# A change to a kernel

A Trainium2 kernel in raw Bass. Each change is traced through the code before it is run; then its result is given, and at the end why.

## The inputs

From the reference program:

~~~python
kernel_name = 'mk_conv_preact_d2_conv_nchw512_f8c2ad'
~~~

The reference program's inputs, by name, type and shape:

~~~text
x: float32 [16, 512, 64, 64]
L0_conv_bases: float32 [1, 512, 64]
L1_conv_dw_w: float32 [512, 1, 3, 3]
L1_conv_dw_b: float32 [512]
L1_conv_bn1_g: float32 [512]
L1_conv_bn1_b: float32 [512]
L1_conv_bn1_m: float32 [512]
L1_conv_bn1_v: float32 [512]
L1_conv_pw_w: float32 [512, 512, 1, 1]
L1_conv_pw_b: float32 [512]
L1_conv_bn2_g: float32 [512]
L1_conv_bn2_b: float32 [512]
L1_conv_bn2_m: float32 [512]
L1_conv_bn2_v: float32 [512]
~~~

## The kernel

This version passes the check below. Parts that the changes do not touch are left out, as marked.

~~~python
# ... lines 1 to 4 stand in the diff
F16 = mybir.dt.float16
ALU = mybir.AluOpType
ACT = mybir.ActivationFunctionType
AX = mybir.AxisListType
P = 128
GROUP = 16
STAGES = 3
EPS_NORM = 1e-6
EPS_GN = 1e-5
EPS_BN = 1e-5
DW_THRESH = 4.0
PW_THRESH = 0.001
BASE_SCALE = 2.0 ** 10
ATTN_SCALE = 2.0 ** 14
PW_SCALE = 2.0 ** 6
# ... lines 20 to 25 stand in the diff
    B, C, HH, WW = x.shape
    K = bases.shape[2]
    N = HH * WW
    T = C // P
    NT = N // P
    GRP = MM // K
    NG = NT // GRP
    NC = N // MM
    NR = HH // ROWS
    CH = ROWS * WW
    LOP = N // 4
# ... lines 37 to 43 stand in the diff
    xv = x.rearrange("b (t p) h w -> b t p (h w)", p=P)
    ov = out.rearrange("b (t p) h w -> b t p (h w)", p=P)
    w_dram = nc.dram_tensor("pw_split", [P, T * 2 * C], F16, kind="Internal").ap()
    with ExitStack() as ctx:
        def sb(name, shape, dt):
            return ctx.enter_context(nc.sbuf_tensor(name, shape, dt))
        step_of = {}
        def sem(name, per, unit=1):
            s = ctx.enter_context(nc.semaphore(name))
            step_of[s] = (per, unit)
            return s
        def nth(s, batch, k):
            per, unit = step_of[s]
            return batch * (per * unit) + k * unit
# ... lines 58 to 60 left out
        featT = pix[:].rearrange("p (i s c) -> p i s c", s=2, c=C)
        hid = pix[:].rearrange("p (j t s m) -> p j t s m", t=T, s=2, m=MM)
        stage = sb("stage", [P, N], F32)
# ... lines 64 to 67 left out
        a_hl = att16[:, 0:N].rearrange("p (i s k) -> p i s k", s=2, k=K)
# ... lines 69 to 71 left out
        res = [pad[:, 0:N], att[:, :]]
# ... lines 73 to 76 left out
        work = sb("work", [P, 4, MM], F32)
        logit = [work[:, i, :].rearrange("p (i k) -> p i k", k=K) for i in range(2)]
        attn = [work[:, 2 + i, :].rearrange("p (i k) -> p i k", k=K) for i in range(2)]
        h32 = [work[:, 2 * i:2 * i + 2, :] for i in range(2)]
        bT = sb("bT", [P, 2, C], F16)
        b_hl = sb("b_hl", [P, T, 2, K], F16)
        b0_hl = sb("b0_hl", [P, T, 2, K], F16)
        ident = sb("ident", [P, P], F32)
        ident16 = sb("ident16", [P, P], F16)
# ... lines 86 to 103 stand in the diff
        c1 = sb("c1", [P, T], F32)
        i2 = sb("i2", [P, T], F32)
        c2 = sb("c2", [P, T], F32)
        banks = ctx.enter_context(nc.psum_tensor("banks", [P, 8, MM], F32))
        lg_ps = [banks[:, g, :].rearrange("p (i k) -> p i k", k=K) for g in range(4)]
        dw_ps = [banks[:, 2 * i:2 * i + 2, :].rearrange("p a (h w) -> p (a h) w", w=WW) for i in range(2)]
# ... lines 110 to 114 left out
        sum_ps = banks[:, 7, 0:1]
        st_ps = banks[:, 7, 0:2]
        sd_ps = banks[:, 7, 2:3]
# ... lines 118 to 138 left out
        a_lov = sem("a_lov", T)
        a_lop = sem("a_lop", T)
# ... lines 141 to 147 left out
        sub_ok = sem("sub_ok", STAGES * NG)
        exp_ok = sem("exp_ok", STAGES * NG)
        att_ok = sem("att_ok", STAGES * NG)
        ahi_ok = sem("ahi_ok", STAGES * NG)
        alo_ok = sem("alo_ok", STAGES * NG)
        max_ok = sem("max_ok", STAGES * NG)
# ... lines 154 to 159 stand in the diff
        n2_ok = sem("n2_ok", STAGES)
        rt_ok = sem("rt_ok", STAGES)
        base_ok = sem("base_ok", STAGES)
        bt_ok = sem("bt_ok", STAGES - 1)
        bhi_ok = sem("bhi_ok", STAGES)
# ... lines 165 to 171 stand in the diff
        c_gm = sem("c_gm", T)
        c_nmg = sem("c_nmg", T)
        c_sq = sem("c_sq", T)
        c_gv = sem("c_gv", T)
        c_var = sem("c_var", T)
        c_pow = sem("c_pow", T)
        c_nb = sem("c_nb", T)
        brd_ok = sem("brd_ok", 1)
        wl_in = sem("wl_in", 1, 16)
        diag_ok = sem("diag_ok", T)
# ... lines 182 to 188 stand in the diff
        hmax_ok = sem("hmax_ok", T)
        mask1_ok = sem("mask1_ok", T)
# ... lines 191 to 202 stand in the diff
            def load_x(batch, t):
                if t in (1, 2):
                    sp.wait_ge(a_lov, nth(a_lov, batch, t))
                    sp.wait_ge(a_lop, nth(a_lop, batch, t))
                sp.dma_start(x_st[t], xv[bass.ds(batch, 1), t].rearrange("a p n -> (a p) n")).then_inc(
# ... lines 208 to 219 stand in the diff
                    sp.wait_ge(x1_ok, nth(x1_ok, b, T * NC))
                    load_x(b + 1, 0)
                for u in range(T):
                    sp.wait_ge(y_ok, nth(y_ok, b, u + 1))
                    sp.dma_start(ov[bass.ds(b, 1), u].rearrange("a p n -> (a p) n"),
                                 res[u % 2]).then_inc(y_out[u % 2], 16)
# ... lines 226 to 248 left out
        def _(pool):
# ... lines 250 to 256 left out
            def body(b, last):
                pow_a(b, T - 1)
                lo_a(b, T - 1)
                for s in range(STAGES):
                    for g in range(NG):
                        n = s * NG + g
                        pool.wait_ge(ahi_ok, nth(ahi_ok, b, n + 1))
                        pool.tensor_tensor(a_hl[:, g * GRP:(g + 1) * GRP, 1, :], attn[g % 2],
                                                     a_hl[:, g * GRP:(g + 1) * GRP, 0, :], ALU.subtract).then_inc(alo_ok, 1)
                    pool.wait_ge(n2_ok, nth(n2_ok, b, s + 1))
                    pool.tensor_tensor(rt, n2, half_c, ALU.pow).then_inc(rt_ok, 1)
                pool.wait_ge(a_lov, nth(a_lov, b, T))
                pool.sem_inc(gate, 1)
# ... lines 270 to 282 stand in the diff
                if not last:
                    for t in range(T - 1):
                        pow_a(b + 1, t)
                        lo_a(b + 1, t)
            pool.memset(ident[:], 0.0)
# ... lines 288 to 294 stand in the diff
            pool.memset(mhalf_c, -0.5).then_inc(setup_p, 1)
            pool.wait_ge(setup_p, 1)
# ... lines 297 to 325 left out
        def _(act):
            def hi_a(batch, t, b_free):
                act.wait_ge(a_norm, nth(a_norm, batch, t + 1))
                if b_free is not None:
                    act.wait_ge(y_ok, nth(y_ok, b_free, t + 1))
                act.activation(feat16[:, t, 0, :], x_st[t], ACT.Identity).then_inc(a_hi, 1)
# ... lines 332 to 348 stand in the diff
                for k in range(PE_TAPS):
                    ins = act.activation(diag[:, t % 2, k, :], ident[:], ACT.Identity, scale=taps[:, t, k:k + 1])
# ... lines 351 to 362 stand in the diff
                act.wait_ge(pw_ok, nth(pw_ok, b, n + 1))
                if j == 0:
                    if u >= 2:
# ... lines 366 to 387 stand in the diff
                            act.wait_ge(sub_ok, nth(sub_ok, b, n + 1))
                            act.activation(logit[g % 2], logit[g % 2], ACT.Exp, scale=1.0 / BASE_SCALE).then_inc(exp_ok, 1)
                        if g >= 1:
                            n = s * NG + g - 1
                            act.wait_ge(att_ok, nth(att_ok, b, n + 1))
                            if g == 1 and s > 0:
                                act.wait_ge(up_ok, nth(up_ok, b, s))
                            act.activation(a_hl[:, (g - 1) * GRP:g * GRP, 0, :], attn[(g - 1) % 2],
                                                     ACT.Identity).then_inc(ahi_ok, 1)
                    if s == STAGES - 1:
                        for g in range(NG):
                            act.wait_ge(tra_ok, nth(tra_ok, b, g + 1))
                            act.activation(aT[:, g * GRP:(g + 1) * GRP, :],
# ... lines 401 to 407 stand in the diff
                    act.activation(upd, up_ps, ACT.Square, accum_out=n2).then_inc(n2_ok, 1)
                    if s < STAGES - 1:
                        act.wait_ge(bt_ok, nth(bt_ok, b, s + 1))
                        act.activation(b_hl[:, :, 0, :], up_t, ACT.Identity).then_inc(bhi_ok, 1)
                    else:
                        act.wait_ge(base_ok, nth(base_ok, b, s + 1))
                        act.activation(bT[:, 0, :], base, ACT.Identity).then_inc(bhi_ok, 1)
                squares(b, 0)
                act.wait_ge(blo_ok, nth(blo_ok, b, STAGES))
# ... lines 417 to 428 stand in the diff
                        image(b, t + 1, 1)
                    hidden(b, t, 3)
# ... lines 431 to 442 stand in the diff
                for h in range(1):
                    act.wait_ge(setup_t, 3 + t)
# ... lines 445 to 450 stand in the diff
        @block.vector
        def _(dve):
            def stats_a(batch, t):
                if t < T - 1:
                    dve.wait_ge(x_in, nth(x_in, batch, t + 1))
                else:
                    dve.wait_ge(x3_in, nth(x3_in, batch, 1))
                for j in range(NC):
                    ins = dve.bn_stats(bn_s[:, j, :], x_st[t][:, j * MM:(j + 1) * MM])
                ins.then_inc(bns_ok, 1)
                dve.wait_ge(bns_ok, nth(bns_ok, batch, t + 1))
                dve.sem_inc(gate, 1)
                dve.bn_aggr(mv, bn_s[:].rearrange("p j s -> p (j s)")).then_inc(a_stat, 1)
            def spread_a(batch, t):
                dve.wait_ge(a_gm, nth(a_gm, batch, t + 1))
                dve.tensor_copy(gm, st_ps).then_inc(gmc_ok, 1)
                dve.wait_ge(gmc_ok, nth(gmc_ok, batch, t + 1))
                dve.tensor_tensor(dev, mv[:, 0:1], gm[:, 0:1], ALU.subtract).then_inc(dif_ok, 1)
                dve.wait_ge(dif_ok, nth(dif_ok, batch, t + 1))
                dve.tensor_tensor(dev, dev, dev, ALU.mult).then_inc(a_dev, 1)
            def scale_a(batch, t):
                dve.wait_ge(a_gv, nth(a_gv, batch, t + 1))
                dve.tensor_scalar(var_a, sd_ps, gm[:, 1:2], EPS_GN, ALU.add, ALU.add).then_inc(a_var, 1)
                dve.wait_ge(a_pow, nth(a_pow, batch, t + 1))
                dve.scalar_tensor_tensor(nb_a, gm[:, 0:1], -1.0, s_a, ALU.mult, ALU.mult).then_inc(a_nb, 1)
                dve.wait_ge(a_nb, nth(a_nb, batch, t + 1))
                dve.tensor_scalar(x_st[t], x_st[t], s_a, nb_a, ALU.mult, ALU.add).then_inc(a_norm, 1)
            def low_a(batch, t):
                dve.wait_ge(a_hi, nth(a_hi, batch, t + 1))
                dve.tensor_tensor(feat16[:, t, 1, LOP:N], x_st[t][:, LOP:N],
# ... lines 481 to 487 stand in the diff
                if n > 0:
                    dve.wait_ge(sub_ok, nth(sub_ok, b, n))
                dve.tensor_reduce(mx, lg_ps[g], AX.X, ALU.max).then_inc(max_ok, 1)
                dve.wait_ge(max_ok, nth(max_ok, b, n + 1))
                dve.tensor_tensor(logit[g % 2], lg_ps[g],
                                            mx.unsqueeze(2).to_broadcast([P, GRP, K]), ALU.subtract).then_inc(sub_ok, 1)
            def normalise(b, n, g):
                dve.wait_ge(exp_ok, nth(exp_ok, b, n + 1))
                if n > 0:
                    dve.wait_ge(att_ok, nth(att_ok, b, n))
                dve.tensor_reduce(sm, logit[g % 2], AX.X, ALU.add).then_inc(sm_ok, 1)
                dve.wait_ge(sm_ok, nth(sm_ok, b, n + 1))
                dve.reciprocal(ri, sm).then_inc(ri_ok, 1)
# ... lines 501 to 510 stand in the diff
                dve.tensor_tensor(den, den, rt, ALU.add).then_inc(den_ok, 1)
                dve.wait_ge(den_ok, nth(den_ok, b, 3 * s + 2))
                dve.reciprocal(den, den).then_inc(den_ok, 1)
                dve.wait_ge(den_ok, nth(den_ok, b, 3 * s + 3))
                dve.tensor_scalar(base, up_ps, den, BASE_SCALE, ALU.mult, ALU.mult).then_inc(base_ok, 1)
                if s < STAGES - 1:
                    dve.wait_ge(bhi_ok, nth(bhi_ok, b, s + 1))
                    dve.tensor_tensor(b_hl[:, :, 1, :], up_t, b_hl[:, :, 0, :], ALU.subtract).then_inc(blo_ok, 1)
                else:
# ... lines 520 to 541 stand in the diff
                for i, k in enumerate(range(PE_TAPS, 9)):
                    dy, dx = k // 3, k % 3
                    dve.scalar_tensor_tensor(
# ... lines 545 to 587 stand in the diff
                        if g >= 1:
                            normalise(b, s * NG + g - 1, g - 1)
# ... lines 590 to 635 stand in the diff
                ins.then_inc(setup_v, 1)
# ... lines 637 to 639 left out
            step(dve.tensor_scalar(prm[:, V1, :], prm[:, V1, :], EPS_BN, None, ALU.add))
            step(dve.tensor_scalar(prm[:, V2, :], prm[:, V2, :], EPS_BN, None, ALU.add))
# ... lines 642 to 655 left out
            for t in range(T):
# ... lines 657 to 662 left out
                step(dve.tensor_scalar(taps[:, t, :], taps[:, t, :], prm[:, G1, t:t + 1], None, ALU.mult))
            assert n[0] == SETUP_V, n[0]
            dve.tensor_tensor(c1[:], prm[:, DWB, :], prm[:, B1, :], ALU.add)
            dve.tensor_tensor(c2[:], prm[:, PWB, :], prm[:, B2, :], ALU.add)
            dve.tensor_scalar(i2[:], prm[:, G2, :], 1.0 / PW_SCALE, None, ALU.mult).then_inc(setup_v, 1)
            for t in range(T - 1):
# ... lines 669 to 676 stand in the diff
        @block.tensor
        def _(pe):
            mm = nc.tensor.matmul
            def stat_a(batch, t):
                pe.wait_ge(a_stat, nth(a_stat, batch, t + 1))
                mm(st_ps, gavg[:], mv, start=True, stop=True).then_inc(a_gm, 1)
            def spread_a(batch, t):
                pe.wait_ge(a_dev, nth(a_dev, batch, t + 1))
                mm(sd_ps, gavg[:], dev, start=True, stop=True).then_inc(a_gv, 1)
            def logits(bh, g, tiles):
                for i in range(GRP):
                    nt = g * GRP + i
                    px = slice(nt * P, (nt + 1) * P)
                    for t in tiles:
                        for fs, bs in ((0, 0), (0, 1), (1, 0)):
                            ins = mm(lg_ps[g][:, i, :], feat16[:, t, fs, px], bh[:, t, bs, :],
                                     start=(i == 0 and t == 0 and fs + bs == 0),
                                     stop=(t == T - 1 and fs == 1), skip_group_check=True)
                return ins
            def turn_block(b, e):
                if e >= 3:
# ... lines 698 to 704 stand in the diff
                        px = slice((4 * blk + i) * P, (4 * blk + i + 1) * P)
                        ins = nc.tensor.transpose(out_v[:, i, fs, :], feat16[:, t, fs, px], ident16[:])
                ins.then_inc(trx_ok, 1)
            def turn_attn(b, g):
                pe.wait_ge(alo_ok, nth(alo_ok, b, (STAGES - 1) * NG + g + 1))
# ... lines 710 to 712 left out
                for i in range(GRP):
                    ins = nc.tensor.transpose(tr_ps[g % 2][:, i * P:(i + 1) * P],
                                              a_hl[:, g * GRP + i].rearrange("p s k -> p (s k)"), ident16[:])
                ins.then_inc(tra_ok, 1)
            def update(b, s, g):
                for i in range(GRP):
                    nt = g * GRP + i
# ... lines 720 to 727 stand in the diff
            def recon(b, t):
                for j in range(NC):
                    n = t * NC + j
                    if n >= 2:
                        pe.wait_ge(x1_ok, nth(x1_ok, b, n - 1))
                    mm(mm_ps[j % 2], bT[:, 0, t * P:(t + 1) * P], aT[:, 4 * j:4 * j + 4, :],
                       start=True, stop=False)
                    mm(mm_ps[j % 2], bT[0:K, 1, t * P:(t + 1) * P], aT[0:K, 4 * j:4 * j + 4, :],
                                 start=False, stop=True).then_inc(rec_ok, 1)
# ... lines 737 to 750 left out
            def pointwise(b, u, j):
# ... lines 752 to 758 left out
                for t in range(T):
                    if n == 0:
                        pe.wait_ge(w_ok, nth(w_ok, b, t + 1))
                    for ws, hs in ((0, 0), (0, 1), (1, 0)):
                        ins = mm(pw_ps[n % 4], w16[:, t, ws, u * P:(u + 1) * P], hid[:, j, t, hs, :],
                                 start=(t == 0 and ws + hs == 0), stop=(t == T - 1 and ws == 1))
                ins.then_inc(pw_ok, 1)
            def body(b, last):
# ... lines 767 to 792 stand in the diff
                    else:
                        pe.wait_ge(blo_ok, nth(blo_ok, b, s))
                        for g in range(NG):
                            logits(b_hl, g, range(T)).then_inc(lg_ok, 1)
                    for g in range(NG):
                        pe.wait_ge(alo_ok, nth(alo_ok, b, s * NG + g + 1))
                        ins = update(b, s, g)
                    ins.then_inc(up_ok, 1)
# ... lines 801 to 808 stand in the diff
                        pe.wait_ge(n2_ok, nth(n2_ok, b, s + 1))
                        pe.sem_inc(gate, 1)
                        for t in range(T):
                            ins = nc.tensor.transpose(up_t[:, t, :], base[0:K, t * P:(t + 1) * P], ident[0:K, 0:K])
                        ins.then_inc(bt_ok, 1)
                pe.wait_ge(blo_ok, nth(blo_ok, b, STAGES))
# ... lines 815 to 854 stand in the diff
            pe.wait_ge(prm_in, 16 * 11)
            nc.tensor.transpose(banks[:, 7, 0:10 * T], prm_rows, ident[0:10 * T, 0:10 * T]).then_inc(setup_t, 1)
            pe.wait_ge(setup_v, 10)
            for t in range(T):
                ins = mm(up_ps[:, 0:K], onesf, work[:, 2, t * K:(t + 1) * K], start=(t == 0), stop=(t == T - 1))
            ins.then_inc(setup_t, 1)
            pe.wait_ge(w_in, 16)
            for t in range(T):
                for u in range(T):
                    ins = mm(banks[:, t, u * P:(u + 1) * P], stage[:, u * C + t * P:u * C + (t + 1) * P], scaled,
                             start=True, stop=True)
                ins.then_inc(setup_t, 1)
# ... lines 867 to 872 stand in the diff
_INS = ['x', 'L0_conv_bases', 'L1_conv_dw_w', 'L1_conv_dw_b', 'L1_conv_bn1_g', 'L1_conv_bn1_b', 'L1_conv_bn1_m',
        'L1_conv_bn1_v', 'L1_conv_pw_w', 'L1_conv_pw_b', 'L1_conv_bn2_g', 'L1_conv_bn2_b', 'L1_conv_bn2_m',
        'L1_conv_bn2_v']
def kernel(**inputs):
    import numpy as _np
    import concourse.bacc as _bacc
# ... lines 879 to 891 left out
~~~

## The check

Each version is built for the chip and then run in the instruction-level simulator with its race detector on. The run must end, and the outputs must be finite and agree with the reference within bounds. A version can fail by a data race, a semaphore race, a deadlock, NaN or inf, wrong values, a read of memory that it has not written, or a refusal by the build. The simulator fills memory that was never written with NaN and refuses most reads of bytes that still belong to an earlier tile.

## Change 1, to the kernel above

~~~diff
--- before.py
+++ after.py
@@ -1,4 +1,5 @@
 from contextlib import ExitStack
+import numpy as np
 import concourse.bass as bass
 from concourse import mybir
 F32 = mybir.dt.float32
@@ -20,6 +21,8 @@
 PE_TAPS = 4
 ROWS = 16
 MM = 512
+def below(x):
+    return float(np.nextafter(np.float32(x), np.float32(0.0)))
 def conv_preact_block(
     nc, x, bases, dw_w, dw_b, bn1_g, bn1_b, bn1_m, bn1_v, pw_w, pw_b, bn2_g, bn2_b, bn2_m, bn2_v, out,
 ):
@@ -37,7 +40,9 @@
     PW = WW + 2
     DVE_TAPS = 9 - PE_TAPS
     INV_N = 1.0 / N
-    EV_OWNER = ['a' if e < 8 or e % 2 else 'v' for e in range(NT)]
+    BLOCKS = [(i % 2, i // 2) for i in range(NT // 2)] + [(t, i) for t in (2, 3) for i in range(NT // 4)]
+    EARLY = NT // 2
+    EV_OWNER = ['v' if (e in (0, 2, 4) if e < EARLY else e % 2 == 0) else 'a' for e in range(NT)]
     EV_DVE = EV_OWNER.count('v')
     EV_NTH = [EV_OWNER[:e + 1].count(EV_OWNER[e]) for e in range(NT)]
     assert C == 512 and K == 64 and CH == 2 * MM and T == 4
@@ -86,18 +91,22 @@
         fold = sb("fold", [P, P], F32)
         gavg = sb("gavg", [P, P], F32)
         onesf, scaled, prm_rows = pad[:, 0:P], pad[:, P:2 * P], pad[0:10 * T, 2 * P:3 * P]
-        ones16 = sb("ones16", [P, 1], F16)
-        small = sb("small", [P, 96], F32)
+        asum = sb("asum", [P, NG, K], F32)
+        small = sb("small", [P, 140], F32)
         col = lambda i, n=1: small[:, i:i + n]
-        half_c, mhalf_c = col(0), col(1)
+        half_c, mhalf_c, one_c, dwt_c, pwt_c = col(0), col(1), col(10), col(11), col(36)
         bn_s = sb("bn_s", [P, NC, 6], F32)
         mv, dev, gm, var_a, s_a, nb_a = col(2, 2), col(4), col(5, 2), col(7), col(8), col(9)
         mx, sm, ri = col(12, GRP), col(20, GRP), col(28, GRP)
-        s_col, n2, rt, den = col(36), col(37), col(38), col(39)
-        sums, sm1, nmg, sq, var_c, s_c, nb_c = col(40, NC), col(48), col(49), col(50), col(51), col(52), col(53)
-        hmx, hm1 = col(54, NR), col(58)
+        n2, rt, den = col(37), col(38), col(39)
+        sums, sm1, nmg, sq, var_c, s_c, nb_c = (
+            [col(o + i * w, w) for i in range(2)]
+            for o, w in ((96, NC), (112, 1), (114, 1), (116, 1), (118, 1), (120, 1), (122, 1)))
+        hov = [col(40 + i * NR, NR) for i in range(2)]
+        rov = [col(124 + i * NC, NC) for i in range(2)]
+        hm1 = col(58)
         mask1 = col(60, T)
-        rmx, rm1, mask2 = col(64, NR), col(68), col(69)
+        rm1, mask2 = col(68), col(69)
         prm = sb("prm", [P, 10, T], F32)
         DWB, G1, B1, M1, V1, PWB, G2, B2, M2, V2 = range(10)
         taps = sb("taps", [P, T, 9], F32)
@@ -154,6 +163,8 @@
         sm_ok = sem("sm_ok", STAGES * NG)
         ri_ok = sem("ri_ok", STAGES * NG)
         den_ok = sem("den_ok", STAGES * 3)
+        asum_ok = sem("asum_ok", STAGES * NG)
+        ssum_ok = sem("ssum_ok", STAGES)
         up_ok = sem("up_ok", STAGES)
         upc_ok = sem("upc_ok", STAGES)
         fold_ok = sem("fold_ok", STAGES)
@@ -165,7 +176,7 @@
         blo_ok = sem("blo_ok", STAGES)
         tra_ok = sem("tra_ok", NG)
         aT_ok = sem("aT_ok", NG)
-        xr_in = sem("xr_in", T, 16)
+        xr_in = [sem(f"xr_in{i}", T, 16) for i in range(NR)]
         rec_ok = sem("rec_ok", T * NC)
         x1_ok = sem("x1_ok", T * NC)
         c_sum = sem("c_sum", T)
@@ -182,7 +193,7 @@
         img_ok = sem("img_ok", T * NR)
         dwp_ok = sem("dwp_ok", T * NR)
         tap_ok = sem("tap_ok", T * NR * DVE_TAPS)
-        dwm_ok = sem("dwm_ok", T * NR)
+        hov_ok = sem("hov_ok", T * NR)
         h32_ok = sem("h32_ok", T * NR)
         hhi_ok = sem("hhi_ok", T * NR)
         hlo_ok = sem("hlo_ok", T * NR)
@@ -191,12 +202,15 @@
         w_ok = sem("w_ok", T)
         pw_ok = sem("pw_ok", T * NC)
         r_ok = sem("r_ok", T * NC)
-        rmx_ok = sem("rmx_ok", T * NR)
+        rov_ok = sem("rov_ok", T * NC)
         rmax_ok = sem("rmax_ok", T)
         mask2_ok = sem("mask2_ok", T)
         y_ok = sem("y_ok", T)
         y_out = [sem(f"y_out{i}", T // 2, 16) for i in range(2)]
         SETUP_V = 13 + 4 * T
+        def place_T(e):
+            t, i = BLOCKS[e]
+            return featT[:, 4 * i:4 * i + 4, :, t * P:(t + 1) * P]
         block = ctx.enter_context(nc.Block())
         @block.sync
         def _(sp):
@@ -208,12 +222,15 @@
                     x_in if t < T - 1 else x3_in, 16)
             def body(b, last):
                 for t in range(T):
-                    if t == 0:
-                        sp.wait_ge(a_lov, nth(a_lov, b, T - 1))
-                        sp.wait_ge(a_lop, nth(a_lop, b, T - 1))
-                    else:
-                        sp.wait_ge(x1_ok, nth(x1_ok, b, t * NC))
-                    sp.dma_start(stage[:], xv[bass.ds(b, 1), t].rearrange("a p n -> (a p) n")).then_inc(xr_in, 16)
+                    for j in range(NR):
+                        if t > 0:
+                            sp.wait_ge(x1_ok, nth(x1_ok, b, (t - 1) * NC + 2 * j + 2))
+                        elif j == 0:
+                            sp.wait_ge(a_lov, nth(a_lov, b, T - 1))
+                            sp.wait_ge(a_lop, nth(a_lop, b, T - 1))
+                        sp.dma_start(stage[:, j * CH:(j + 1) * CH],
+                                     xv[bass.ds(b, 1), t, :, j * CH:(j + 1) * CH].rearrange("a p n -> (a p) n")
+                                     ).then_inc(xr_in[j], 16)
                     if t == 0:
                         sp.dma_start(w16[:].rearrange("p t s c -> p (t s c)"), w_dram).then_inc(wl_in, 16)
                 if not last:
@@ -270,13 +287,14 @@
                 pool.memset(pad[:], 0.0).then_inc(brd_ok, 1)
                 def pow_c(t):
                     pool.wait_ge(c_var, nth(c_var, b, t + 1))
-                    pool.tensor_tensor(s_c, var_c, mhalf_c, ALU.pow).then_inc(c_pow, 1)
+                    pool.tensor_tensor(s_c[t % 2], var_c[t % 2], mhalf_c, ALU.pow).then_inc(c_pow, 1)
                 pow_c(0)
+                pow_c(1)
                 for t in range(T):
                     for j in range(NR):
                         n = t * NR + j
-                        if j == 2 and t + 1 < T:
-                            pow_c(t + 1)
+                        if j == 3 and t + 2 < T:
+                            pow_c(t + 2)
                         pool.wait_ge(hhi_ok, nth(hhi_ok, b, n + 1))
                         pool.tensor_tensor(hid[:, 2 * j:2 * j + 2, t, 1, :], h32[n % 2],
                                                      hid[:, 2 * j:2 * j + 2, t, 0, :], ALU.subtract).then_inc(hlo_ok, 1)
@@ -288,7 +306,9 @@
             pool.memset(ident16[:], 0.0)
             pool.memset(fold[:], 0.0)
             pool.memset(gavg[:], 1.0 / GROUP)
-            pool.memset(ones16[:], 1.0)
+            pool.memset(one_c, 1.0)
+            pool.memset(dwt_c, -below(DW_THRESH))
+            pool.memset(pwt_c, -below(PW_THRESH))
             pool.memset(onesf, 1.0)
             pool.memset(scaled, 0.0)
             pool.memset(half_c, 0.5)
@@ -332,17 +352,17 @@
             def squares(b, t):
                 act.wait_ge(c_nmg, nth(c_nmg, b, t + 1))
                 act.activation(pix32[:, :, t, :], feat[:, t, :].rearrange("p (j m) -> p j m", m=MM),
-                               ACT.Square, bias=nmg, accum_out=sq).then_inc(c_sq, 1)
+                               ACT.Square, bias=nmg[t % 2], accum_out=sq[t % 2]).then_inc(c_sq, 1)
             def image(b, t, j):
                 if j == 0:
                     act.wait_ge(c_nb, nth(c_nb, b, t + 1))
                     if t == 0:
                         act.wait_ge(brd_ok, nth(brd_ok, b, 1))
                 if t > 0:
-                    act.wait_ge(dwm_ok, nth(dwm_ok, b, (t - 1) * NR + min(j + 2, NR)))
+                    act.wait_ge(tap_ok, nth(tap_ok, b, ((t - 1) * NR + min(j + 2, NR)) * DVE_TAPS))
                 act.activation(img[:, 1 + j * ROWS:1 + (j + 1) * ROWS, 1:1 + WW],
                                          feat[:, t, j * CH:(j + 1) * CH].rearrange("p (h w) -> p h w", w=WW),
-                                         ACT.Identity, bias=nb_c, scale=s_c).then_inc(img_ok, 1)
+                                         ACT.Identity, bias=nb_c[t % 2], scale=s_c[t % 2]).then_inc(img_ok, 1)
             def diagonals(b, t):
                 if t > 1:
                     act.wait_ge(dwp_ok, nth(dwp_ok, b, (t - 1) * NR))
@@ -351,12 +371,16 @@
                 ins.then_inc(diag_ok, 1)
             def hidden(b, t, j):
                 n = t * NR + j
-                act.wait_ge(dwm_ok, nth(dwm_ok, b, n + 1))
+                act.wait_ge(tap_ok, nth(tap_ok, b, (n + 1) * DVE_TAPS))
                 if n >= 2:
                     act.wait_ge(hlo_ok, nth(hlo_ok, b, n - 1))
                 hv = h32[n % 2].rearrange("p a (h w) -> p (a h) w", w=WW)
                 act.activation(hv, dw_ps[n % 2], ACT.Relu, bias=c1[:, t:t + 1]).then_inc(h32_ok, 1)
                 act.wait_ge(h32_ok, nth(h32_ok, b, n + 1))
+                if t >= 2 and j == 0:
+                    act.wait_ge(hmax_ok, nth(hmax_ok, b, t - 1))
+                act.activation(hid[:, 2 * j:2 * j + 2, t, 1, :], h32[n % 2], ACT.Relu, bias=dwt_c,
+                               accum_out=hov[t % 2][:, j:j + 1]).then_inc(hov_ok, 1)
                 act.activation(hid[:, 2 * j:2 * j + 2, t, 0, :], h32[n % 2], ACT.Identity).then_inc(hhi_ok, 1)
             def result(b, u, j):
                 n = u * NC + j
@@ -366,22 +390,29 @@
                         act.wait_ge(y_out[u % 2], nth(y_out[u % 2], b, u // 2))
                 act.activation(res[u % 2][:, j * MM:(j + 1) * MM], pw_ps[n % 4], ACT.Relu,
                                        bias=c2[:, u:u + 1], scale=i2[:, u:u + 1]).then_inc(r_ok, 1)
+            def over(b, u, j):
+                n = u * NC + j
+                act.wait_ge(r_ok, nth(r_ok, b, n + 1))
+                if n >= 4:
+                    act.wait_ge(rov_ok, nth(rov_ok, b, n - 3))
+                if u >= 2 and j == 0:
+                    act.wait_ge(rmax_ok, nth(rmax_ok, b, u - 1))
+                act.activation(work[:, n % 4, :], res[u % 2][:, j * MM:(j + 1) * MM], ACT.Relu, bias=pwt_c,
+                               accum_out=rov[u % 2][:, j:j + 1]).then_inc(rov_ok, 1)
             def take_block(b, e):
                 act.wait_ge(trx_ok, nth(trx_ok, b, e + 1))
-                act.activation(featT[:, 4 * (e % 8):4 * (e % 8) + 4, :, (e // 8) * P:(e // 8 + 1) * P],
+                act.activation(place_T(e),
                                tr_ps[e % 3].rearrange("p (i s c) -> p i s c", s=2, c=P),
                                ACT.Identity).then_inc(eva_ok, 1)
             def body(b, last):
-                mine = [e for e in range(NT) if EV_OWNER[e] == 'a']
-                for e in mine[0:11]:
-                    take_block(b, e)
+                mine = [e for e in range(EARLY, NT) if EV_OWNER[e] == 'a']
                 hi_a(b, T - 1, None)
-                for e in mine[11:16]:
+                for e in mine[0:4]:
                     take_block(b, e)
                 for s in range(STAGES):
                     for g in range(NG + 1):
                         if s == 0 and g == 1:
-                            for e in mine[16:]:
+                            for e in mine[4:]:
                                 take_block(b, e)
                         if g < NG:
                             n = s * NG + g
@@ -401,7 +432,6 @@
                                            tr_ps[g % 2].rearrange("p (i n) -> p i n", n=P),
                                            ACT.Identity).then_inc(aT_ok, 1)
                     act.wait_ge(up_ok, nth(up_ok, b, s + 1))
-                    act.activation(s_col, sum_ps, ACT.Identity)
                     act.activation(upd, up_ps, ACT.Identity).then_inc(upc_ok, 1)
                     act.wait_ge(fold_ok, nth(fold_ok, b, s + 1))
                     act.wait_ge(upc_ok, nth(upc_ok, b, s + 1))
@@ -417,12 +447,13 @@
                 diagonals(b, 0)
                 for j in range(NR):
                     image(b, 0, j)
+                squares(b, 1)
+                diagonals(b, 1)
                 for t in range(T):
                     hidden(b, t, 0)
                     hidden(b, t, 1)
-                    if t + 1 < T:
-                        squares(b, t + 1)
-                        diagonals(b, t + 1)
+                    if t + 2 < T:
+                        squares(b, t + 2)
                     hidden(b, t, 2)
                     if t + 1 < T:
                         image(b, t + 1, 0)
@@ -431,12 +462,23 @@
                     if t + 1 < T:
                         image(b, t + 1, 2)
                         image(b, t + 1, 3)
+                    if t + 2 < T:
+                        diagonals(b, t + 2)
                 for u in range(T):
                     for j in range(NC):
                         result(b, u, j)
-                        if not last and (u, j) in ((1, 2), (2, 5), (3, 7)):
+                        if j > 0:
+                            over(b, u, j - 1)
+                        if not last and (u, j) in ((1, 2), (2, 6), (3, 7)):
                             hi_a(b + 1, u - 1, b)
+                        if not last and u == T - 1:
+                            for e in (2 * j - 2, 2 * j - 1):
+                                if e >= 0 and EV_OWNER[e] == 'a':
+                                    take_block(b + 1, e)
+                    over(b, u, NC - 1)
                 if not last:
+                    take_block(b + 1, EARLY - 2)
+                    take_block(b + 1, EARLY - 1)
                     act.wait_ge(y_ok, nth(y_ok, b, T))
                     act.wait_ge(y_out[1], nth(y_out[1], b + 1, 0))
             for t in range(T):
@@ -445,6 +487,9 @@
                     act.activation(w16[:, t, 0, :], banks[:, t, :], ACT.Identity).then_inc(setup_a, 1)
             for t in range(T - 1):
                 hi_a(0, t, None)
+            for e in range(EARLY):
+                if EV_OWNER[e] == 'a':
+                    take_block(0, e)
             with act.Fori(0, B - 1) as b:
                 body(b, False)
             body(B - 1, True)
@@ -481,7 +526,7 @@
                                   feat16[:, t, 0, LOP:N], ALU.subtract).then_inc(a_lov, 1)
             def take_block(b, e):
                 dve.wait_ge(trx_ok, nth(trx_ok, b, e + 1))
-                dve.tensor_copy(featT[:, 4 * (e % 8):4 * (e % 8) + 4, :, (e // 8) * P:(e // 8 + 1) * P],
+                dve.tensor_copy(place_T(e),
                                 tr_ps[e % 3].rearrange("p (i s c) -> p i s c", s=2, c=P)).then_inc(evv_ok, 1)
             def softmax(b, n, g):
                 dve.wait_ge(lg_ok, nth(lg_ok, b, n + 1))
@@ -501,10 +546,14 @@
                 dve.wait_ge(ri_ok, nth(ri_ok, b, n + 1))
                 if n >= 2:
                     dve.wait_ge(alo_ok, nth(alo_ok, b, n - 1))
+                    dve.wait_ge(asum_ok, nth(asum_ok, b, n - 1))
                 dve.scalar_tensor_tensor(attn[g % 2], logit[g % 2], ATTN_SCALE,
                                                    ri.unsqueeze(2).to_broadcast([P, GRP, K]), ALU.mult, ALU.mult).then_inc(att_ok, 1)
+                dve.wait_ge(att_ok, nth(att_ok, b, n + 1))
+                dve.tensor_reduce(asum[:, g, :], attn[g % 2].rearrange("p i k -> p k i"), AX.X,
+                                  ALU.add).then_inc(asum_ok, 1)
             def rebase(b, s):
-                dve.wait_ge(fold_ok, nth(fold_ok, b, s + 1))
+                dve.wait_ge(ssum_ok, nth(ssum_ok, b, s + 1))
                 dve.tensor_scalar(den, sum_ps, EPS_NORM * ATTN_SCALE, EPS_NORM, ALU.add, ALU.mult).then_inc(den_ok, 1)
                 dve.wait_ge(den_ok, nth(den_ok, b, 3 * s + 1))
                 dve.wait_ge(rt_ok, nth(rt_ok, b, s + 1))
@@ -520,22 +569,26 @@
                     dve.wait_ge(bhi_ok, nth(bhi_ok, b, s + 1))
                     dve.tensor_tensor(bT[:, 1, :], base, bT[:, 0, :], ALU.subtract).then_inc(blo_ok, 1)
             def add_x(b, t):
-                dve.wait_ge(xr_in, nth(xr_in, b, t + 1))
+                if t >= 2:
+                    dve.wait_ge(c_sum, nth(c_sum, b, t - 1))
                 for j in range(NC):
+                    if j % 2 == 0:
+                        dve.wait_ge(xr_in[j // 2], nth(xr_in[j // 2], b, t + 1))
                     dve.wait_ge(rec_ok, nth(rec_ok, b, t * NC + j + 1))
                     dve.scalar_tensor_tensor(
                         feat[:, t, j * MM:(j + 1) * MM], mm_ps[j % 2], 1.0 / (BASE_SCALE * ATTN_SCALE),
-                        stage[:, j * MM:(j + 1) * MM], ALU.mult, ALU.add, accum_out=sums[:, j:j + 1]).then_inc(x1_ok, 1)
+                        stage[:, j * MM:(j + 1) * MM], ALU.mult, ALU.add,
+                        accum_out=sums[t % 2][:, j:j + 1]).then_inc(x1_ok, 1)
                 dve.wait_ge(x1_ok, nth(x1_ok, b, (t + 1) * NC))
-                dve.tensor_reduce(sm1, sums, AX.X, ALU.add).then_inc(c_sum, 1)
+                dve.tensor_reduce(sm1[t % 2], sums[t % 2], AX.X, ALU.add).then_inc(c_sum, 1)
             def mean_c(b, t):
                 dve.wait_ge(c_gm, nth(c_gm, b, t + 1))
-                dve.tensor_scalar(nmg, st_ps[:, 0:1], -INV_N, None, ALU.mult).then_inc(c_nmg, 1)
+                dve.tensor_scalar(nmg[t % 2], st_ps[:, 0:1], -INV_N, None, ALU.mult).then_inc(c_nmg, 1)
             def scale_c(b, t):
                 dve.wait_ge(c_gv, nth(c_gv, b, t + 1))
-                dve.tensor_scalar(var_c, sd_ps, INV_N, EPS_GN, ALU.mult, ALU.add).then_inc(c_var, 1)
+                dve.tensor_scalar(var_c[t % 2], sd_ps, INV_N, EPS_GN, ALU.mult, ALU.add).then_inc(c_var, 1)
                 dve.wait_ge(c_pow, nth(c_pow, b, t + 1))
-                dve.tensor_tensor(nb_c, nmg, s_c, ALU.mult).then_inc(c_nb, 1)
+                dve.tensor_tensor(nb_c[t % 2], nmg[t % 2], s_c[t % 2], ALU.mult).then_inc(c_nb, 1)
             def depthwise(b, t, j):
                 n = t * NR + j
                 dve.wait_ge(dwp_ok, nth(dwp_ok, b, n + 1))
@@ -545,43 +598,33 @@
                         dw_ps[n % 2], img[:, j * ROWS + dy:(j + 1) * ROWS + dy, dx:dx + WW],
                         taps[:, t, k:k + 1], dw_ps[n % 2], ALU.mult, ALU.add).then_inc(tap_ok, 1)
                     dve.wait_ge(tap_ok, nth(tap_ok, b, n * DVE_TAPS + i + 1))
-                dve.tensor_reduce(hmx[:, j:j + 1], dw_ps[n % 2], AX.XY, ALU.max).then_inc(dwm_ok, 1)
             def prune(b, t):
-                dve.wait_ge(dwm_ok, nth(dwm_ok, b, (t + 1) * NR))
-                dve.tensor_reduce(hm1, hmx, AX.X, ALU.max).then_inc(hmax_ok, 1)
+                dve.wait_ge(hov_ok, nth(hov_ok, b, (t + 1) * NR))
+                dve.tensor_reduce(hm1, hov[t % 2], AX.X, ALU.add).then_inc(hmax_ok, 1)
                 dve.wait_ge(hmax_ok, nth(hmax_ok, b, t + 1))
-                dve.tensor_scalar(mask1[:, t:t + 1], hm1, c1[:, t:t + 1], DW_THRESH, ALU.add, ALU.is_ge).then_inc(mask1_ok, 1)
+                dve.tensor_scalar(mask1[:, t:t + 1], hm1, 0.0, None, ALU.is_gt).then_inc(mask1_ok, 1)
                 dve.wait_ge(mask1_ok, nth(mask1_ok, b, t + 1))
                 if t == 0:
                     dve.wait_ge(wl_in, nth(wl_in, b, 1))
                 dve.tensor_scalar(w16[:, t], w16[:, t], mask1[:, t:t + 1], None, ALU.mult).then_inc(w_ok, 1)
-            def maxima(b, u, j):
-                dve.wait_ge(r_ok, nth(r_ok, b, u * NC + 2 * j + 2))
-                dve.tensor_reduce(rmx[:, j:j + 1], res[u % 2][:, j * CH:(j + 1) * CH], AX.X, ALU.max).then_inc(rmx_ok, 1)
             def finish(b, u):
-                dve.wait_ge(rmx_ok, nth(rmx_ok, b, (u + 1) * NR))
-                dve.tensor_reduce(rm1, rmx, AX.X, ALU.max).then_inc(rmax_ok, 1)
+                dve.wait_ge(rov_ok, nth(rov_ok, b, (u + 1) * NC))
+                dve.tensor_reduce(rm1, rov[u % 2], AX.X, ALU.add).then_inc(rmax_ok, 1)
                 dve.wait_ge(rmax_ok, nth(rmax_ok, b, u + 1))
-                dve.tensor_scalar(mask2, rm1, PW_THRESH, None, ALU.is_ge).then_inc(mask2_ok, 1)
+                dve.tensor_scalar(mask2, rm1, 0.0, None, ALU.is_gt).then_inc(mask2_ok, 1)
                 dve.wait_ge(mask2_ok, nth(mask2_ok, b, u + 1))
                 dve.scalar_tensor_tensor(res[u % 2], res[u % 2], mask2, feat[:, u, :], ALU.mult, ALU.add).then_inc(y_ok, 1)
             def body(b, last):
-                mine = [e for e in range(NT) if EV_OWNER[e] == 'v']
-                low_a(b, T - 2)
-                stats_a(b, T - 1)
+                mine = [e for e in range(EARLY, NT) if EV_OWNER[e] == 'v']
+                spread_a(b, T - 1)
+                scale_a(b, T - 1)
                 take_block(b, mine[0])
                 take_block(b, mine[1])
-                spread_a(b, T - 1)
-                take_block(b, mine[2])
-                take_block(b, mine[3])
-                scale_a(b, T - 1)
-                for e in mine[4:8]:
-                    take_block(b, e)
                 low_a(b, T - 1)
                 for s in range(STAGES):
                     for g in range(NG + 1):
                         if s == 0 and g == 1:
-                            for e in mine[8:]:
+                            for e in mine[2:]:
                                 take_block(b, e)
                         if g < NG:
                             softmax(b, s * NG + g, g)
@@ -590,46 +633,48 @@
                     rebase(b, s)
                 add_x(b, 0)
                 mean_c(b, 0)
+                add_x(b, 1)
                 scale_c(b, 0)
+                mean_c(b, 1)
                 for t in range(T):
                     depthwise(b, t, 0)
-                    if t + 1 < T:
-                        add_x(b, t + 1)
+                    if t == 0:
+                        scale_c(b, 1)
+                    if t + 2 < T:
+                        add_x(b, t + 2)
                     depthwise(b, t, 1)
-                    if t + 1 < T:
-                        mean_c(b, t + 1)
+                    if t + 2 < T:
+                        mean_c(b, t + 2)
                     depthwise(b, t, 2)
-                    if t + 1 < T:
-                        scale_c(b, t + 1)
+                    if t > 0:
+                        prune(b, t - 1)
+                    if t + 2 < T:
+                        scale_c(b, t + 2)
                     depthwise(b, t, 3)
-                    prune(b, t)
-                for u in range(T):
-                    for j in range(NR):
-                        if not last:
-                            if (u, j) == (0, 0):
-                                stats_a(b + 1, 0)
-                            if (u, j) == (0, 2):
-                                spread_a(b + 1, 0)
-                            if (u, j) == (0, 3):
-                                scale_a(b + 1, 0)
-                            if (u, j) == (1, 2):
-                                low_a(b + 1, 0)
-                            if (u, j) == (1, 3):
-                                stats_a(b + 1, 1)
-                            if (u, j) == (2, 2):
-                                scale_a(b + 1, 1)
-                            if (u, j) == (2, 3):
-                                low_a(b + 1, 1)
-                            if (u, j) == (3, 2):
-                                spread_a(b + 1, 2)
-                            if (u, j) == (3, 3):
-                                scale_a(b + 1, 2)
-                        maxima(b, u, j)
-                    finish(b, u)
-                    if not last and u == 1:
-                        spread_a(b + 1, 1)
-                    if not last and u == 2:
-                        stats_a(b + 1, 2)
+                prune(b, T - 1)
+                if not last:
+                    stats_a(b + 1, 0)
+                    spread_a(b + 1, 0)
+                    scale_a(b + 1, 0)
+                finish(b, 0)
+                if not last:
+                    low_a(b + 1, 0)
+                finish(b, 1)
+                if not last:
+                    stats_a(b + 1, 1)
+                    spread_a(b + 1, 1)
+                    scale_a(b + 1, 1)
+                    low_a(b + 1, 1)
+                finish(b, 2)
+                if not last:
+                    for e in (0, 2, 4):
+                        take_block(b + 1, e)
+                    stats_a(b + 1, 2)
+                    spread_a(b + 1, 2)
+                    scale_a(b + 1, 2)
+                    low_a(b + 1, 2)
+                    stats_a(b + 1, 3)
+                finish(b, 3)
             n = [0]
             def step(ins):
                 n[0] += 1
@@ -669,8 +714,10 @@
                 stats_a(0, t)
                 spread_a(0, t)
                 scale_a(0, t)
-                if t < T - 2:
-                    low_a(0, t)
+                low_a(0, t)
+            for e in (0, 2, 4):
+                take_block(0, e)
+            stats_a(0, T - 1)
             with dve.Fori(0, B - 1) as b:
                 body(b, False)
             body(B - 1, True)
@@ -698,7 +745,7 @@
                     own, ev = (evv_ok, EV_NTH[e - 3]) if EV_OWNER[e - 3] == 'v' else (eva_ok, EV_NTH[e - 3])
                     pe.wait_ge(own, nth(own, b, ev))
                 pe.sem_inc(gate, 1)
-                t, blk = e // 8, e % 8
+                t, blk = BLOCKS[e]
                 out_v = tr_ps[e % 3].rearrange("p (i s c) -> p i s c", s=2, c=P)
                 for i in range(4):
                     for fs in range(2):
@@ -720,8 +767,6 @@
                     first, end = nt == 0, nt == NT - 1
                     mm(up_ps, a_hl[:, nt].rearrange("p s k -> p (s k)"), featT[:, nt, 0, :],
                        start=first, stop=False, skip_group_check=True)
-                    mm(sum_ps, a_hl[:, nt].rearrange("p s k -> p (s k)"), ones16[:],
-                       start=first, stop=end, skip_group_check=True)
                     ins = mm(up_ps[0:K], a_hl[:, nt, 0, :], featT[:, nt, 1, :],
                              start=False, stop=end, skip_group_check=True)
                 return ins
@@ -767,26 +812,22 @@
                 for s in range(STAGES):
                     if s == 0:
                         for g in range(NG):
-                            logits(b0_hl, g, [0, 1])
-                        for e in range(0, 8):
-                            turn_block(b, e)
+                            logits(b0_hl, g, [0])
                         stat_a(b, T - 1)
-                        for e in range(8, 12):
-                            turn_block(b, e)
+                        for g in range(NG):
+                            logits(b0_hl, g, [1])
                         spread_a(b, T - 1)
-                        for e in range(12, 16):
-                            turn_block(b, e)
                         pe.wait_ge(a_lov, nth(a_lov, b, T - 1))
                         pe.wait_ge(a_lop, nth(a_lop, b, T - 1))
                         for g in range(NG):
                             logits(b0_hl, g, [2])
-                        for e in range(16, 24):
+                        for e in range(EARLY, EARLY + 5):
                             turn_block(b, e)
                         pe.wait_ge(a_lov, nth(a_lov, b, T))
                         pe.wait_ge(a_lop, nth(a_lop, b, T))
                         for g in range(NG):
                             logits(b0_hl, g, [T - 1]).then_inc(lg_ok, 1)
-                        for e in range(24, NT):
+                        for e in range(EARLY + 5, NT):
                             turn_block(b, e)
                         pe.wait_ge(evv_ok, nth(evv_ok, b, EV_DVE))
                         pe.wait_ge(eva_ok, nth(eva_ok, b, NT - EV_DVE))
@@ -801,8 +842,13 @@
                     if s == STAGES - 1:
                         for g in range(NG):
                             turn_attn(b, g)
+                    pe.wait_ge(asum_ok, nth(asum_ok, b, (s + 1) * NG))
+                    for half in range(2):
+                        for g in range(NG):
+                            ins = mm(sum_ps[half * K:(half + 1) * K], asum[:, g, :], one_c,
+                                     start=(g == 0), stop=(g == NG - 1))
+                    ins.then_inc(ssum_ok, 1)
                     pe.wait_ge(upc_ok, nth(upc_ok, b, s + 1))
-                    mm(sum_ps, fold[:], s_col, start=True, stop=True)
                     mm(up_ps, fold[:], upd, start=True, stop=True).then_inc(fold_ok, 1)
                     if s < STAGES - 1:
                         pe.wait_ge(base_ok, nth(base_ok, b, s + 1))
@@ -815,40 +861,51 @@
                 pe.wait_ge(aT_ok, nth(aT_ok, b, NG))
                 def mean_c(t):
                     pe.wait_ge(c_sum, nth(c_sum, b, t + 1))
-                    mm(st_ps[:, 0:1], gavg[:], sm1, start=True, stop=True).then_inc(c_gm, 1)
+                    mm(st_ps[:, 0:1], gavg[:], sm1[t % 2], start=True, stop=True).then_inc(c_gm, 1)
                 def var_c_(t):
                     pe.wait_ge(c_sq, nth(c_sq, b, t + 1))
-                    mm(sd_ps, gavg[:], sq, start=True, stop=True).then_inc(c_gv, 1)
+                    mm(sd_ps, gavg[:], sq[t % 2], start=True, stop=True).then_inc(c_gv, 1)
                 recon(b, 0)
                 mean_c(0)
+                recon(b, 1)
                 var_c_(0)
+                mean_c(1)
                 for t in range(T):
                     depthwise(b, t, 0)
+                    if t == 0:
+                        var_c_(1)
                     depthwise(b, t, 1)
-                    if t + 1 < T:
-                        recon(b, t + 1)
+                    if t + 2 < T:
+                        recon(b, t + 2)
                     depthwise(b, t, 2)
-                    if t + 1 < T:
-                        mean_c(t + 1)
+                    if t + 2 < T:
+                        mean_c(t + 2)
                     depthwise(b, t, 3)
-                    if t + 1 < T:
-                        var_c_(t + 1)
+                    if t + 2 < T:
+                        var_c_(t + 2)
                 for u in range(T):
                     for j in range(NC):
                         pointwise(b, u, j)
-                        if not last:
-                            if (u, j) == (0, 2):
-                                stat_a(b + 1, 0)
-                            if (u, j) == (0, 4):
-                                spread_a(b + 1, 0)
-                            if (u, j) == (1, 7):
-                                stat_a(b + 1, 1)
-                            if (u, j) == (2, 3):
-                                spread_a(b + 1, 1)
-                            if (u, j) == (3, 4):
-                                stat_a(b + 1, 2)
-                            if (u, j) == (3, 5):
-                                spread_a(b + 1, 2)
+                        if last:
+                            continue
+                        if (u, j) == (0, 2):
+                            stat_a(b + 1, 0)
+                        if (u, j) == (0, 4):
+                            spread_a(b + 1, 0)
+                        if (u, j) == (2, 3):
+                            stat_a(b + 1, 1)
+                        if (u, j) == (2, 4):
+                            spread_a(b + 1, 1)
+                        if (u, j) == (3, 4):
+                            stat_a(b + 1, 2)
+                        if (u, j) == (3, 5):
+                            spread_a(b + 1, 2)
+                        if u == T - 1:
+                            if j == 0:
+                                pe.wait_ge(a_lov, nth(a_lov, b + 1, 2))
+                                pe.wait_ge(a_lop, nth(a_lop, b + 1, 2))
+                            turn_block(b + 1, 2 * j)
+                            turn_block(b + 1, 2 * j + 1)
                 if not last:
                     pe.wait_ge(r_ok, nth(r_ok, b, T * NC))
             pe.wait_ge(const_ok, 1)
@@ -867,6 +924,10 @@
             for t in range(T - 1):
                 stat_a(0, t)
                 spread_a(0, t)
+            pe.wait_ge(a_lov, T - 1)
+            pe.wait_ge(a_lop, T - 1)
+            for e in range(EARLY):
+                turn_block(0, e)
             with pe.Fori(0, B - 1) as b:
                 body(b, False)
             body(B - 1, True)
~~~

### Trace

1. Hunks in order.
- Lines 1 to 46: `below`; `BLOCKS`, `EARLY` = 16, `EV_OWNER` (early blocks 0, 2, 4 and late even blocks on DVE).
- Buffers: `ones16` and `s_col` go; `asum`, `one_c`, `dwt_c`, `pwt_c`, `hov`, `rov` arrive; `sums`, `sm1`, `nmg`, `sq`, `var_c`, `s_c`, `nb_c` get two copies; `small` grows to 140 columns.
- Semaphores: `asum_ok`, `ssum_ok`, four `xr_in`, `hov_ok`, `rov_ok`; `dwm_ok` and `rmx_ok` go.
- SP: residual load in four `stage` chunks.
- Pool: `pow_c` runs two tiles ahead; new memsets.
- ACT: `hidden` and `over` count excess by `accum_out`; its takes of the first 16 blocks move into the previous batch; `squares` two ahead.
- DVE: `asum` reduction, `rebase` on `ssum_ok`, `add_x` two ahead, masks by `is_gt`, tail reordered.
- PE: transposes early, sums over `asum`, `mean_c`/`var_c_`/`recon` two ahead.

2. Do the columns of `small` overlap? `hov` is 40..47, `hm1` 58, `mask1` 60..63, `rm1` 68, `mask2` 69, `sums` 96..111, pairs 112..123, `rov` 124..139. Columns 10, 11 and 36 are constants written by Pool before `setup_p`. All fit in 140, and none overlap.

3. May early blocks of batch b+1 overwrite `hid` of batch b? One j of `hid` is 4·2·512 = 4096 F16 elements; four i of `featT` are 4·2·512 = 4096. Block e covers i-group e//2 for e < 16. PE issues `pointwise(b, 3, j)` and then `turn_block(b + 1, 2 * j)` and 2j+1. The taker waits `trx_ok` for e, and the Trainium skill states that MATMULs complete in program order. For j = 0, 4 and 7 the destination is exactly the `hid` j just read for the last time. This closes.

4. Can the early transposes hang? PE at (3,0) waits `a_lov` 2, from `low_a(b + 1, 1)`, ahead of `finish(b, 2)`. Block 3 needs block 0 evicted by DVE after `finish(b, 2)`, whose `rov_ok` counts come from u = 2. Block 6 at j = 3 needs block 3, taken by ACT at j = 2. Block 15 at j = 7 needs 12, taken by ACT at j = 7 after `hi_a(b + 1, 2, b)`, which needs PE's `spread_a` at (3,5), already issued. No cycle here. `stats_a(b + 1, 3)` before `finish(b, 3)` needs the x3 load; where SP issues that load is left out, so it is not decided.

5. Do the late blocks hang? PE turns 16..20, then waits `a_lov` T. DVE takes 16 and 18, then runs `low_a`, whose `a_hi` comes from ACT before ACT takes 17. PE's 23 needs 20, taken by DVE at g = 1 after `softmax` 0, which needs only the first `lg_ok`. ACT takes 17, 19, 21, 23 and 25 onwards at g = 1. The order holds.

6. `stage` chunks: for t > 0, chunk j waits `x1_ok` (t−1)·8 + 2j + 2, exactly the two readers of its 1024 columns. Each `xr_in[j]` has one DMA in flight: t = 1, j = 0 issues only after t = 0, j = 0 was consumed. The count b·64 + 16(t+1) agrees.

7. `hidden` uses `hid[.., 1, :]` as a scratch output before Pool's lo part. Pool waits `hhi_ok`, from a later ACT instruction, and the Trainium skill gives ACT a strict FIFO. `hov[t % 2]` is reused at t ≥ 2 after `hmax_ok` t−1. `rov` follows the same pattern with `rmax_ok`. `over` writes `work` after `r_ok`; slot n−4 is held by `rov_ok` n−3. These close.

8. Sums: `asum[:, g, :]` is rewritten in the next stage after `rebase` waited on `ssum_ok`, which follows PE's reads. `attn` rewriting waits `asum_ok` n−1. Two matmul chains go to partitions 0..63 and 64..127, different quadrants, so neither `start` clears the other's bits. `upd` and `up_ps` keep their `upc_ok` and `fold_ok` chain. `rebase` also reads `up_ps` after `rt_ok`, derived from ACT's post-fold square. This closes.

9. Bank 7 holds `st_ps` (columns 0, 1) and `sd_ps` (column 2). PE's new order is `recon(b, 0)`, `mean_c(0)`, `recon(b, 1)`, `var_c_(0)`, `mean_c(1)`. DVE's is `add_x(b, 0)`, `mean_c(b, 0)`, `add_x(b, 1)`, `scale_c(b, 0)`, `mean_c(b, 1)`. Is DVE's read in `scale_c(b, 0)` ordered before PE's write in `mean_c(1)`?
PE's `mean_c(1)` has one wait, `c_sum` at nth(b, 2), incremented by the `tensor_reduce` ending `add_x(b, 1)`. That stands before `scale_c(b, 0)` on DVE. DVE reads `sd_ps` after `c_gv` 1, from `var_c_(0)`, which stands before `mean_c(1)` on PE. So after `c_sum` 2 and `c_gv` 1 both engines are free: PE writes banks[:, 7, 0:1] while DVE reads banks[:, 7, 2:3]. `c_var`, which marks the read's completion, is awaited by Pool, not PE.

10. Could timing hide it? `c_gv` 1 follows one 4096-element ACT square; `add_x(b, 1)` is eight 512-column DVE operations and a reduce, about as long or longer. If `c_gv` arrives first, `c_sum` 2 releases both accesses together. The bytes differ, but the Trainium skill's PSUM page says two engines on one bank × quadrant raise `PSUM_COLLISION` even at disjoint columns, and asks for ordering by bank.

11. Did the removed order guard this? Formerly `mean_c(t + 1)` on PE stood after `depthwise(b, t, 2)`, which depends on images using `nb_c`, hence on `scale_c(t)` being done. For t = 1 that protection has gone.

12. Are later tiles safe? `mean_c(2)` follows `recon(b, 2)`, whose `x1_ok` waits reach into `add_x(b, 2)`, issued on DVE after `scale_c(b, 1)`. `var_c_(1)` needs `c_sq` 2, hence `c_nmg` 2 and the DVE read of `st_ps`. Those are ordered, as are `stat_a` of the next batch at (2,3), after `scale_a(b + 1, 0)`, and at (3,4). Only `mean_c(1)` stands open.

13. Values: for fp32 r, `r - below(thr)` is positive exactly when r ≥ thr, and a sum of non-negative terms is positive if any is, so the masks agree in exact terms. `pow_c(1)` before the hlo loop needs `c_var` 2 after `depthwise(b, 0, 0)`, which needs no hlo. Pool does not hang there.

14. Weighing: the block moves, chunked loads and counts close; the x3 load stays unseen. The fault that stands is the unordered pair on bank 7, `mean_c(1)` on PE against `scale_c(b, 0)` on DVE, present in every batch. The forecast is a data race by PSUM bank; the remaining doubt is whether disjoint columns are reported.

Verdict before the run: it fails with a data race (chance of passing: 30 in 100).

### Result

The version failed with a data race.

~~~text
PsumBankConflict: PSUM bank conflict (core 0): PE WRITE(banks) and the earlier DVE READ(banks) both use PSUM bank 7, partitions 0-31, and nothing orders them: the earlier instruction is DVE instruction #218 and engine PE is only synchronized with DVE instructions through #217.
Prior Instruction I-2332 : DVE TensorScalarPtr wait:S[c_gv]>=R[DVE_tmp_2287] out=[dt.float32@small_set+118:[[140, 128], [1, 1]]] in=[dt.float32@banks_set+3586:[[4096, 128], [1, 1]], 0.000244140625, 0.00001] op0=AluOpType.mult reverse0=False op1=AluOpType.add reverse1=False apply_transpose=False is_tensor_scalar_addr=False is_scalar_tensor_tensor=False is_tensor_tensor_scan=False negate_second_output=False  update:S[c_var]++1
Current Instruction I-5549 :  PE Matmult wait:S[c_sum]>=R[PE_tmp_5441] out=[dt.float32@banks_set+3584:[[4096, 128], [1, 1]]] in=[dt.float32@small_set+113:[[140, 128], [1, 1]], dt.float32@gavg_set:[[128, 128], [1, 128]]] start_tensor_calc=True stop_tensor_calc=True tile_size=(128, 128) tile_position=(0, 0)  update:S[c_gm]++1
~~~

## Trying a fix

Steps 9 to 11 found this. I-5549 is PE's `mean_c(1)`, writing bank 7 at 3584 after its `c_sum` wait; I-2332, DVE instruction #218, is the `sd_ps` read at 3586 in `scale_c(b, 0)`. PE knows DVE only through #217, so it lacks a wait on `c_var`.

~~~diff
--- before.py
+++ after.py
@@ -870,4 +870,5 @@
                 recon(b, 1)
                 var_c_(0)
+                pe.wait_ge(c_var, nth(c_var, b, 1))
                 mean_c(1)
                 for t in range(T):
~~~

The first `c_var` increment of the batch comes from the very read of `sd_ps`, so PE now writes after it. The read needs only `var_c_(0)`, already issued, so no cycle forms; the second increment needs `var_c_(1)`, after the wait, so the count is safe. Later PE writes to bank 7 are ordered after DVE's reads there by `c_sum`, `c_nmg`, `a_stat`, `a_dev` or `asum_ok`. The open risk is a hidden fault in left-out lines, chiefly where the x3 load stands before `stats_a(b + 1, 3)`. Chance of passing: 80 in 100.

The patched version failed with a data race.

~~~text
RaceCondition: Single-core race (core 0)
WRITE(work) without proper synchronization with prior op READ(work) which is Pool instruction #69, but this WRITE is only synchronized with Pool instructions through #68.
Prior Instruction I-503 :  PL TensorTensor wait:S[hhi_ok]>=R[Pool_tmp_500] out=[dt.float16@pix_set+19968:[[32768, 128], [4096, 2], [1, 512]]] in=[dt.float32@work_set:[[2048, 128], [1, 1024]], dt.float16@pix_set+19456:[[32768, 128], [4096, 2], [1, 512]]] op=AluOpType.subtract  update:S[hlo_ok]++1
Current Instruction I-1056 : ACT Activation wait:S[r_ok]>=R[Activation_tmp_1047] out=[dt.float32@work_set:[[2048, 128], [1, 512]], dt.float32@small_set+124:[[140, 128], [1, 1]]] in=[dt.float32@pad_set:[[4356, 128], [1, 512]], dt.float32@small_set+36:[[140, 128], [1, 1]], 1, 0] func=ActivationFunctionType.Relu  update:S[rov_ok]++1
~~~

### A second try, on top of the first

The bank 7 race is gone; another that it hid now shows. I-503 is Pool's `hlo_ok` subtraction. Its output offset 19968 is 4·4096 + 3·1024 + 512, so `j` is 2 and `t` is 3: n = 14, reading `h32[0]`, the first 1024 columns of `work`. I-1056 is ACT's `over(b, 0, 0)` from the change, writing `work[:, 0, :]` as scratch. Its `r_ok` wait likely proves, through left-out waits in `pointwise`, only the subtraction for the chunk just multiplied. `hidden(b, 3, 3)` waits for `hlo_ok` n − 1 = 14, which ends at n = 13, so Pool #69 stays unordered. Slots 2 and 3 have the same slip against n = 15. One wait for all T·NR `hlo_ok` counts before the first `over` of a batch orders every slot; later calls follow on ACT.

~~~diff
--- before.py
+++ after.py
@@ -394,4 +394,6 @@
                 n = u * NC + j
                 act.wait_ge(r_ok, nth(r_ok, b, n + 1))
+                if n == 0:
+                    act.wait_ge(hlo_ok, nth(hlo_ok, b, T * NR))
                 if n >= 4:
                     act.wait_ge(rov_ok, nth(rov_ok, b, n - 3))
~~~

Pool's sixteenth subtraction needs only `hhi_ok` 16, from `hidden(b, 3, 3)`, which ACT issued before any `over`, so the wait cannot hang. No `hlo_ok` increment can follow before the next batch's `hidden`, so the count is exact. The next batch's DVE writes of `work` come after `finish(b, 3)` has counted every `rov_ok`. What weighs against passing is a further hidden race in the batch tail or the unseen x3 load. Chance of passing: 77 in 100.

The patched version passed the check.

The run confirms that both faults are gone and that the x3 load causes no deadlock; it was not run on a chip. The `c_var` wait is exact. The `hlo_ok` wait cures the second fault with slightly more order than needed: for n = 0 and 1, 15 counts would do, so some overlap with Pool's sixteenth subtraction is given up. That `pointwise` proves only its own chunk was guessed from left-out lines.

## Why change 1 failed

Two rules decide it. The first is from the Trainium skill's PSUM page: two engines on one bank and quadrant need an order, even at disjoint columns. In the passing kernel `mean_c(t + 1)` on PE stood after `depthwise(b, t, 2)`, which depends on images using `nb_c`, written at the end of `scale_c(b, t)`. DVE also ran `add_x(b, 1)` after `scale_c(b, 0)`, so the `c_sum` wait itself covered the read. The change removed both protections.

The second is that a buffer reused as scratch must wait for the last read by its former user. Before the change ACT wrote nothing into `work` between the last `hidden` of a batch and the softmax of the next; the guard in `over`, `if n >= 4:`, skips the first trip through the four slots.

On a chip, the PSUM page says an overlap raises `PSUM_COLLISION` and mostly gives the reader wrong data; whether the two overlap in time there is not run.

The trace in hindsight. The forecast was right; step 9 decided it, naming the exact pair. Step 14's doubt about disjoint columns is settled: the checker reports bank and partitions.

Step 7 is false: "slot n−4 is held by `rov_ok` n−3 ... These close." That wait exists only for n ≥ 4, and for n = 0 to 3 `work` is still `h32`. The first try's run showed the race, which the bank conflict had hidden.

Step 4 left the x3 load open; the patched version did not deadlock.

To carry over. When a software pipeline is deepened, recheck each PSUM bank that small statistics share: for every access whose order changed, check that it is ordered, directly or through other engines, after the last access to that bank and quadrant by another engine. A wait on a later compute instruction of that engine also serves, as `c_sum` did before the change; a wait on an earlier one does not. When scratch is reused, check the first trips that a guard such as `if n >= 4` skips.
